# A change to a kernel

A Trainium2 kernel in Tile for eight cores. Each change is traced through the code before it is run; then its result is given, and at the end why.

## The inputs

From the reference program:

~~~python
kernel_name = 'mk_perceiver_d1_seqx_r2_c3dde8'
~~~

The reference program's inputs, by name, type and shape, before any split over the cores:

~~~text
x: bfloat16 [1, 512, 512]
ctx_768: bfloat16 [1, 8192, 384]
L0_xattn_Wq: bfloat16 [512, 512]
L0_xattn_bq: bfloat16 [512]
L0_xattn_Wk: bfloat16 [384, 512]
L0_xattn_bk: bfloat16 [512]
L0_xattn_Wv: bfloat16 [384, 512]
L0_xattn_bv: bfloat16 [512]
L0_xattn_W1: bfloat16 [512, 1024]
L0_xattn_b1: bfloat16 [1024]
L0_xattn_W2: bfloat16 [1024, 512]
L0_xattn_b2: bfloat16 [512]
L0_attn_Wqkv: bfloat16 [512, 1536]
L0_attn_Wout: bfloat16 [512, 512]
L0_ffn_w_gate: bfloat16 [1408, 512]
L0_ffn_w_up: bfloat16 [1408, 512]
L0_ffn_w_down: bfloat16 [512, 1408]
~~~

## The kernel

This version passes the check below. Parts that the changes do not touch are left out, as marked.

~~~python
import numpy as np
import concourse.bass as bass
from concourse import mybir
BF = mybir.dt.bfloat16
F32 = mybir.dt.float32
U32 = mybir.dt.uint32
AF = mybir.ActivationFunctionType
OP = mybir.AluOpType
AX = mybir.AxisListType
GROUPS = [list(range(8))]
MAGIC = 1.5 * 2.0**22
NEG = -1e30
L_MIN, L_MAX = 1e-20, 1e25
ISCALE = 1.0 / float(np.sqrt(32.0))
def input_shard_spec():
    A = ("core_a", "core_b", "hbm")
    return {
        "x": (None, A, None),
        "ctx_768": (None, A, None),
        "L0_ffn_w_gate": (A, None),
        "L0_ffn_w_up": (A, None),
        "L0_ffn_w_down": (A, None),
    }
def _bf16(a):
    import ml_dtypes
    return np.asarray(a, np.float32).astype(ml_dtypes.bfloat16)
def _tables():
# ... lines 28 to 30 left out
    pos = np.arange(512, dtype=np.float32)
    fr = theta[:, None] * pos[None, :]
    cos = np.cos(fr)
    sin = np.sin(fr) * np.where(d < 16, -1.0, 1.0)[:, None]
    rope = np.stack([cos, sin], 1).reshape(128, 2, 8, 64).transpose(2, 0, 1, 3)
    key = np.zeros((128, 4), np.int64)
    for c in range(4):
        key[:, c] = 4 * p + c
    q = np.arange(512).reshape(8, 64)
    dist = q[:, None, None, :] - key[None, :, :, None]
    mask = ((dist >= 0) & (dist <= 255)).astype(np.float32)
    d2 = q[:, :, None] - np.arange(512)[None, None, :]
    mask2 = np.where((d2 >= 0) & (d2 <= 255), 0.0, NEG).astype(np.float32)
    return np.ascontiguousarray(rope, dtype=np.float32), mask, mask2
def kernel(tc, ins, outs):
# ... lines 46 to 63 left out
    W = {k: ins["L0_xattn_" + k] for k in ("Wq", "bq", "Wk", "bk", "Wv", "bv", "W1", "b1", "W2", "b2")}
    wqkv_d, wout_d = ins["L0_attn_Wqkv"], ins["L0_attn_Wout"]
    wg_d, wu_d, wd_d = ins["L0_ffn_w_gate"], ins["L0_ffn_w_up"], ins["L0_ffn_w_down"]
    V, S, G, T = nc.vector, nc.scalar, nc.gpsimd, nc.tensor
    ET = mybir.EngineType
    sb = tc.alloc_tile_pool(name="sb", bufs=1)
    p1 = tc.alloc_tile_pool(name="p1", bufs=1)
    EARLY = {
# ... lines 72 to 74 left out
    def tile(shape, dt, name):
        pool = p1 if name in EARLY else pools.get("late", sb)
        return pool.tile(shape, dt, name=name)
    def after(d, w):
        tc.add_manual_dep(
            d.ins, w.ins.name, mybir.DependencyInfo(mybir.DependencyClass.Sync, mybir.DependencyReason.DATA),
            reason="order",
        )
        return d
    man = tc.manual_schedule(engines={ET.PE, ET.Activation, ET.DVE, ET.SP})
    man.__enter__()
    xs = tile([128, 256], BF, "xs")
    nc.sync.dma_start(out=xs[0:64, :], in_=x_d[:, 0:256])
    nc.scalar.dma_start(out=xs[64:128, :], in_=x_d[:, 256:512])
    consts = tile([128, 384], BF, "consts")
    pair = tile([128, 128], F32, "pair")
    G.dma_start(out=pair[:], in_=pair_d[:, :])
    G.dma_start(out=consts[:], in_=consts_d[:, :])
    ident = consts[:, 0:128]
    sel = consts[:, 128:384].rearrange("p (t r) -> p t r", t=4)
    ctx = tile([128, 8, 384], BF, "ctx")
    ctx_v = ctx_d.rearrange("(p t) c -> p t c", t=8)
    wk = tile([128, 3, 512], BF, "wk")
    wq = tile([128, 4, 512], BF, "wq")
    wv = tile([128, 3, 512], BF, "wv")
    bias = tile([8, 128], BF, "bias")
    bv = tile([128, 512], BF, "bv")
    nc.sync.dma_start(out=ctx[:, 0:4, :], in_=ctx_v[:, 0:4, :])
    nc.sync.dma_start(out=bias[0:4, :], in_=W["bq"].rearrange("(g p) -> g p", p=128))
    nc.sync.dma_start(out=bias[4:8, :], in_=W["bk"].rearrange("(g p) -> g p", p=128))
    nc.sync.dma_start(out=wk[:], in_=W["Wk"].rearrange("(k p) n -> p k n", p=128))
    nc.sync.dma_start(out=wq[:], in_=W["Wq"].rearrange("(k p) n -> p k n", p=128))
    nc.sync.dma_start(out=ctx[:, 4:8, :], in_=ctx_v[:, 4:8, :])
    nc.sync.dma_start(out=wv[:], in_=W["Wv"].rearrange("(k p) n -> p k n", p=128))
    nc.sync.dma_start(out=bv[:], in_=W["bv"][:].unsqueeze(0).broadcast_to([128, 512]))
    pid = nc.sync.partition_id()
    warm = tile([128, 1], F32, "warm")
    nhalf = tile([128, 1], F32, "nhalf")
    V.memset(nhalf[:], -0.5)
    S.activation(warm[:], nhalf[:], AF.Exp)
    VV = tile([128, 8, 16, 33], BF, "VV")
    ones = tile([128, 64], BF, "ones")
    inv512 = tile([128, 128], BF, "inv512")
    psM = tc.alloc_tile_pool(name="psM", bufs=1, space=bass.MemoryType.PSUM)
    psO = tc.alloc_tile_pool(name="psO", bufs=1, space=bass.MemoryType.PSUM)
    psP = tc.alloc_tile_pool(name="psP", bufs=1, space=bass.MemoryType.PSUM)
    def pm(name="pm"):
        return psM.tile([128, 512], F32, name=name, tag="m")
    def pp(i):
        return psP.tile([128, 512], F32, name=f"pp{i}", tag=f"p{i}")
    def heat(ps, n, cols=512):
        for _ in range(n):
            T.matmul(ps[:, 0:cols], lhsT=hot[:, 0:128], rhs=hot[:, 0:cols], start=True, stop=True)
    hot = tile([128, 512], BF, "hot")
    V.memset(hot[:], 0.5)
    heat(pm(), 8)
    ctxT = tile([128, 3, 1024], BF, "ctxT")
    KT = tile([128, 4, 1024], BF, "KT")
    def k_mm(ps, g, n, k):
        T.matmul(
            ps, lhsT=wk[:, k, 128 * g : 128 * g + 128], rhs=ctxT[:, k, 512 * n : 512 * n + 512],
            start=(k == 0), stop=(k == 2),
        )
    def k_ev(ps, g, n):
        V.tensor_scalar(
            out=KT[:, g, 512 * n : 512 * n + 512], in0=ps, scalar1=biasT[:, 4 + g : 5 + g], scalar2=None, op0=OP.add
        )
    def k_proj(ps, g, n):
        for k in range(3):
            k_mm(ps, g, n, k)
        k_ev(ps, g, n)
    def k_ev_act(ps, g, n):
        S.activation(
            KT[:, g, 512 * n : 512 * n + 512], ps, AF.Identity, bias=biasT[:, 4 + g : 5 + g]
        )
    def ctx_T(i, p0, mid=None):
        pks = [pp((p0 + k) % 6) for k in range(3)]
        for k in range(3):
            for t in range(4):
                T.matmul(
                    pks[k][:, 128 * t : 128 * t + 128], lhsT=ctx[:, 4 * i + t, 128 * k : 128 * k + 128], rhs=ident,
                    start=True, stop=True,
                )
            if k == 1 and mid is V:
                V.tensor_copy(ctxT[:, k, 512 * i : 512 * i + 512], pks[k][:])
            else:
                S.copy(out=ctxT[:, k, 512 * i : 512 * i + 512], in_=pks[k][:])
    st1 = tile([128, 6], F32, "st1")
    mv1 = tile([128, 2], F32, "mv1")
    V.bn_stats(out=st1[:], in_=xs[:])
    V.bn_aggr(out=mv1[:], in_=st1[:])
    V.scalar_tensor_tensor(
        out=mv1[:, 1:2], in0=mv1[:, 0:1], scalar=mv1[:, 0:1], in1=mv1[:, 1:2], op0=OP.mult, op1=OP.add
    )
    ps = pm()
# ... lines 170 to 173 left out
    ms1 = tile([128, 2], F32, "ms1")
    V.tensor_scalar(out=ms1[:], in0=ps[:, 0:2], scalar1=256.0, scalar2=None, op0=OP.mult)
    nv1 = tile([128, 2], F32, "nv1")
    V.tensor_tensor(out=nv1[:, 0:1], in0=ms1[:, 0:1], in1=ms1[:, 0:1], op=OP.mult)
    V.scalar_tensor_tensor(
        out=nv1[:, 1:2], in0=ms1[:, 1:2], scalar=1e-5, in1=nv1[:, 0:1], op0=OP.add, op1=OP.subtract
# ... lines 180 to 182 left out
    ln1 = tile([128, 256], BF, "ln1")
    V.tensor_scalar(out=ln1[:], in0=xs[:], scalar1=ms1[:, 0:1], scalar2=rs1[:], op0=OP.subtract, op1=OP.mult)
    biasT = tile([128, 8], F32, "biasT")
    k0 = pp(4)
# ... lines 187 to 214 left out
    xsc = tile([128, 256], F32, "xsc")
    V.tensor_scalar(out=xsc[:], in0=xs[:], scalar1=ms1[:, 0:1], scalar2=None, op0=OP.subtract)
    qT = tile([128, 4, 8, 64], BF, "qT")
    with tc.collective(replica_groups=GROUPS, shared_outs=[qT[:]], sems=1) as cc:
# ... lines 219 to 221 left out
        cc.wait_inc(cc.sems[0], n, acquire=[qT[:]])
    def load(name, shape, src, dt=BF, dst=lambda t: t[:], eng=nc.sync):
        t = tile(shape, dt, name)
        return t, eng.dma_start(out=dst(t), in_=src)
    gu = tile([128, 3, 512], BF, "gu")
    G.memset(gu[96:128, 2, :], 0.0)
    for o, i_ in ((gu[:, 0, :], wg_d[0:128, :]), (gu[0:48, 1, :], wg_d[128:176, :]), (gu[48:128, 1, :], wu_d[0:80, :]), (gu[0:96, 2, :], wu_d[80:176, :])):
        after(nc.sync.dma_start(out=o, in_=i_), q_done)
    dn = tile([128, 704], BF, "dn")
    for h in range(2):
        after(nc.sync.dma_start(out=dn[64 * h : 64 * h + 64, :], in_=wd_d[:, 704 * h : 704 * h + 704]), q_done)
    w1, _ = load("w1", [128, 4, 1024], W["W1"].rearrange("(k p) n -> p k n", p=128))
    wqkv, _ = load("wqkv", [128, 4, 1536], wqkv_d.rearrange("(k p) n -> p k n", p=128))
    w2 = tile([128, 8, 2, 257], BF, "w2")
    for h in range(2):
        nc.sync.dma_start(out=w2[:, :, h, 0:256], in_=W["W2"].rearrange("(k p) n -> p k n", p=128)[:, :, 256 * h : 256 * h + 256])
    b1r, _ = load("b1r", [1, 1024], W["b1"][:].unsqueeze(0))
    b2r = tile([1, 2, 257], BF, "b2r")
    nc.sync.dma_start(out=b2r[:, :, 0:256], in_=W["b2"].rearrange("(o h c) -> o h c", o=1, h=2))
    mask, _ = load(
        "mask", [128, 4, 64], mask_d[bass.ds(pid, 1), :].rearrange("o (p f) -> (o p) f", p=128),
        dst=lambda t: t[:].rearrange("p c q -> p (c q)"),
    )
    rope, _ = load(
        "rope", [128, 2, 64], rope_d[bass.ds(pid, 1), :].rearrange("o (p f) -> (o p) f", p=128), dt=F32,
        dst=lambda t: t[:].rearrange("p c q -> p (c q)"),
    )
    wout = tile([128, 4, 2, 257], BF, "wout")
    for h in range(2):
        nc.sync.dma_start(out=wout[:, :, h, 0:256], in_=wout_d.rearrange("(k p) n -> p k n", p=128)[:, :, 256 * h : 256 * h + 256])
    k2, k3 = pp(2), pm()
    for g, kk in ((2, k2), (3, k3)):
        for k in range(3):
            k_mm(kk[:], g, 0, k)
        k_ev(kk[:], g, 0)
    ctx_T(1, 3, V)
    k0 = psO.tile([128, 512], F32, name="k0o", tag="o")
    k_proj(k0[:], 0, 1)
    def fp4(src, dst, n, tag, pool, f_eng=None, floor=1e-12, cuts=None, steps=False):
        nb = n // 16
        am = pool.tile([128, nb], F32, name="am" + tag, tag="am" + tag)[:]
        sc = pool.tile([128, nb], F32, name="sc" + tag, tag="sc" + tag)[:]
        rc = pool.tile([128, nb], F32, name="rc" + tag, tag="rc" + tag)[:]
        if cuts is None:
            cuts, dst = (0, n), [dst]
        parts = list(zip(cuts[:-1], cuts[1:]))
        xns, ees = [
            [pool.tile([128, b - a], F32, name=f"{w}{tag}_{a}", tag=f"{w}{tag}_{a}")[:] for a, b in parts]
            for w in ("xn", "ee")
        ]
        b3 = lambda a: a.rearrange("p (b e) -> p b e", e=16)
        bc = lambda t, p: t[:, p[0] // 16 : p[1] // 16].unsqueeze(2).broadcast_to([128, (p[1] - p[0]) // 16, 16])
        V.tensor_reduce(out=am, in_=b3(src), axis=AX.X, op=OP.max, apply_absolute_value=True)
        yield
        V.tensor_scalar(out=sc, in0=am, scalar1=1.0 / 6.0, scalar2=floor, op0=OP.mult, op1=OP.max)
        if steps:
            yield
        V.reciprocal(out=rc, in_=sc)
        if steps:
            yield
        V.tensor_scalar(out=rc, in0=rc, scalar1=1.0 - 2.0**-22, scalar2=None, op0=OP.mult)
        yield
        for xn, p in zip(xns, parts):
            V.tensor_tensor(out=b3(xn), in0=b3(src[:, p[0] : p[1]]), in1=bc(rc, p), op=OP.mult)
        yield
        for xn, ee in zip(xns, ees):
            V.tensor_scalar(
                out=ee.bitcast(U32), in0=xn.bitcast(U32), scalar1=0x7F800000, scalar2=None, op0=OP.bitwise_and
            )
        if steps:
            yield
        for ee in ees:
            V.tensor_scalar(out=ee, in0=ee, scalar1=1.0, scalar2=MAGIC, op0=OP.max, op1=OP.mult)
        yield
        e = f_eng or V
        for xn, ee in zip(xns, ees):
            e.tensor_tensor(out=xn, in0=xn, in1=ee, op=OP.add)
        if e is V:
            yield
        for xn, ee in zip(xns, ees):
            e.tensor_tensor(out=xn, in0=xn, in1=ee, op=OP.subtract)
        if e is V:
            yield
        for xn, d, p in zip(xns, dst, parts):
            e.tensor_tensor(out=b3(d[:]), in0=b3(xn), in1=bc(sc, p), op=OP.mult)
        yield
    def run(g):
        for _ in g:
            pass
    def v_steps(h0, nh, t0, cut):
        ps = pm()
        pv = ps[:, 0 : 4 * 32 * nh].rearrange("p (t c) -> p t c", t=4)
        for i in range(4):
            for k in range(3):
                T.matmul(
                    pv[:, i, :], lhsT=ctxT[:, k, 128 * (t0 + i) : 128 * (t0 + i) + 128],
                    rhs=wv[:, k, 32 * h0 : 32 * (h0 + nh)], start=(k == 0), stop=(k == 2),
                )
            if i == 3:
                V.tensor_tensor(
# ... lines 322 to 326 left out
            if i % cut == cut - 1:
                yield
    def k_steps(g, n):
        ps = pm()
        for k in range(3):
            k_mm(ps[:], g, n, k)
            if k == 2:
                k_ev(ps[:], g, n)
            yield
    guq = tile([128, 3, 512], BF, "guq")
    dnq = tile([128, 704], BF, "dnq")
# ... lines 338 to 342 left out
    def q_steps():
        for i in range(3):
            yield from fp4(gu[:, i, :], guq[:, i, :], 512, "w", pP, f_eng=G)
        for h in range(2):
            yield from fp4(dn[:, 352 * h : 352 * h + 352], dnq[:, 352 * h : 352 * h + 352], 352, "d", pP, f_eng=G)
    wsum = tile([128, 16], F32, "wsum")
    ones_c = tile([128, 1], F32, "ones_c")
    eps5 = tile([128, 1], F32, "eps5")
    eps29 = tile([128, 1], F32, "eps29")
    G.memset(ones_c[:], 1.0)
    G.memset(eps5[:], 1e-5)
    G.memset(eps29[:], 1e-29)
    def mean_steps():
        for m in range(8):
            V.tensor_reduce(out=wsum[:, m : m + 1], in_=w2[:, m, :, 0:256], axis=AX.XY, op=OP.add)
            yield
        for m in range(4):
            V.tensor_reduce(out=wsum[:, 8 + m : 9 + m], in_=wout[:, m, :, 0:256], axis=AX.XY, op=OP.add)
            yield
        V.tensor_reduce(out=wsum[0:1, 12:13], in_=b2r[:, :, 0:256], axis=AX.XY, op=OP.add)
        for h in range(2):
            V.tensor_scalar(out=w2[:, :, h, 256], in0=wsum[:, 0:8], scalar1=1.0 / 512, scalar2=None, op0=OP.mult)
            V.tensor_scalar(out=wout[:, :, h, 256], in0=wsum[:, 8:12], scalar1=1.0 / 512, scalar2=None, op0=OP.mult)
            V.tensor_scalar(out=b2r[:, h, 256:257], in0=wsum[0:1, 12:13], scalar1=1.0 / 512, scalar2=None, op0=OP.mult)
        yield
    def gt_steps(i):
        ps = pm()
        pv = ps[:].rearrange("p (k c) -> p k c", k=4)
        for k in range(4):
            T.matmul(pv[:, k, :], lhsT=guq[:, i, 128 * k : 128 * k + 128], rhs=ident, start=True, stop=True)
        w = 128 if i < 2 else 96
        V.tensor_copy(guT[:, :, 128 * i : 128 * i + w], pv[:, :, 0:w])
        yield
    def dt_steps(j):
        ps = pm()
        pv = ps[:].rearrange("p (k c) -> p k c", k=4)
        for i in range(3):
            b = 3 * j + i
            w = 128 if b < 5 else 64
            T.matmul(pv[0:w, i, :], lhsT=dnq[:, 128 * b : 128 * b + w], rhs=ident, start=True, stop=True)
        m = 3 if j == 0 else 2
        V.tensor_copy(dnT[:, 3 * j : 3 * j + m, :], pv[:, 0:m, :])
        if j:
            V.tensor_copy(dnT[0:64, 5, :], pv[0:64, 2, :])
        yield
    def bcast(dst, src):
        with tc.collective(replica_groups=GROUPS, shared_outs=[dst[:]], sems=1) as cc:
            n = cc.remote_dma_broadcast_einops(
                dst[:].rearrange("p r k c -> p r (k c)"), src[:].rearrange("p k c -> p (k c)"),
                remote_sem=cc.sems[0], repeat="R p f -> S p R f",
            )
            cc.wait_inc(cc.sems[0], n, acquire=[dst[:]])
    GH = [(0, 3), (3, 3), (6, 3), (9, 3), (12, 3), (15, 1)]
    recvs = {}
# ... lines 397 to 400 left out
    def exchange(gi, o_ps, pP):
        h0, nh = GH[gi]
        ol = pP.tile([128, 4, nh, 33], BF, name="ol", tag="ol")
        V.tensor_copy(ol[:].rearrange("p t h f -> p (t h f)"), o_ps[:, 0 : 132 * nh])
        recvs[gi] = recv = tile([128, 4 * nh * 33], BF, f"recv{gi}")
        with tc.collective(replica_groups=GROUPS, shared_outs=[recv[:]], sems=1) as cc:
            n = cc.remote_dma_broadcast_einops(
                recv[:], ol[:].rearrange("p t h f -> p (t h f)"), remote_sem=cc.sems[0],
                rearrange="R (S p) f -> S (R p) f",
            )
            cc.wait_inc(cc.sems[0], n, acquire=[recv[:]])
    def receive(gi, ps):
        h0, nh = GH[gi]
        rv = recvs[gi][:].rearrange("p (t f) -> p t f", t=4)
        for qt in range(4):
            T.matmul(ps[0:64, 0 : nh * 33], lhsT=sel[:, qt, :], rhs=rv[:, qt, :], start=(qt == 0), stop=(qt == 3))
        pv = ps[0:64, 0 : nh * 33].rearrange("p (h f) -> p h f", f=33)
        V.reciprocal(out=rcl[:, h0 : h0 + nh], in_=pv[:, :, 32])
        V.tensor_copy(lall[:, h0 : h0 + nh], pv[:, :, 32])
        V.tensor_tensor(
            out=attn[:, 32 * h0 : 32 * (h0 + nh)].rearrange("p (h d) -> p h d", d=32), in0=pv[:, :, 0:32],
            in1=rcl[:, h0 : h0 + nh].unsqueeze(2).broadcast_to([64, nh, 32]), op=OP.mult,
        )
    def flip(ps, c0, w):
        p0 = c0 % 128
        T.matmul(
            ps[p0 : p0 + w, 448:512], lhsT=attn[:, c0 : c0 + w], rhs=ident[0:64, 0:64], start=True, stop=True,
        )
        V.tensor_copy(attnT[p0 : p0 + w, c0 // 128, :], ps[p0 : p0 + w, 448:512])
    def recv_steps(gi):
        ps = pm()
        receive(gi, ps)
        yield
        if gi > 0:
            flip(ps, 128 * (gi - 1), 128)
            yield
    def col(fn, *a):
        fn(*a)
        yield
    units = [(g, [(3 * g + i, t) for i in range(3)]) for g in range(5) for t in range(8)]
    units += [(5, [(15, t) for t in ts]) for ts in ((0, 1, 2), (3, 4, 5), (6, 7))]
    NU = len(units)
    bg = {i: [] for i in range(NU)}
    def step(it):
        next(it, None)
    VS = lambda g, t0: (v_steps(3 * g, 3 if g < 4 else 4, t0, 2), 2)
    KS = lambda g, n: (k_steps(g, n), 3)
    def act(fn, *a):
        fn(*a)
        yield
    def lay(u, counts, items):
        flat = [it for it, n in items for _ in range(n)]
        for c in counts:
            for _ in range(c):
                if flat:
                    bg[u].append((step, flat.pop(0)))
            u += 1
        assert not flat
    lay(
        0, [1] * 16,
        [VS(0, 4), KS(1, 1), VS(1, 0), VS(1, 4), KS(2, 1), VS(2, 0), VS(2, 4)],
    )
    lay(
        16, [1, 1, 1, 1, 1, 1, 1, 2, 1, 1, 1, 1, 1, 1, 2, 2, 1, 1, 1, 1],
        [(recv_steps(0), 1), VS(3, 0), VS(3, 4), (gt_steps(0), 1), (gt_steps(1), 1), (gt_steps(2), 1),
         (act(bcast, wgu, guT), 1), (recv_steps(1), 2), KS(3, 1), (dt_steps(0), 1), (dt_steps(1), 1),
         (act(bcast, wdn, dnT), 1), VS(4, 0), VS(4, 4), (recv_steps(2), 2)],
    )
    lay(38, [1, 1], [(recv_steps(3), 2)])
    for i in (36, 37):
        bg[i].append((lambda it: heat(pm(), 1), None))
    qs = q_steps()
    ms = mean_steps()
    for i in range(3, 31):
        bg[i] += [(step, qs)]
    for i in range(24, 39):
        bg[i] += [(step, ms)]
    def s_unit(i):
        g, prs = units[i]
        s_ps = psS.tile([128, 3, 512], F32, name="s_ps", tag="s")
        for c, (h, t) in enumerate(prs):
            j, blk = h % 4, h // 4
            T.matmul(
                s_ps[:, c, :], lhsT=KT[32 * j : 32 * j + 32, blk, 128 * t : 128 * t + 128],
                rhs=qT[32 * j : 32 * j + 32, blk].rearrange("p r q -> p (r q)"), start=True, stop=True,
            )
        return s_ps
    psP.release()
    psS = tc.alloc_tile_pool(name="psS", bufs=2, space=bass.MemoryType.PSUM, reuse_waits="tile")
    pP = tc.alloc_tile_pool(name="pP", bufs=3)
    spend = {0: s_unit(0), 1: s_unit(1)}
    run(v_steps(0, 3, 0, 4))
    o_ps = None
    for i in range(NU):
        g, prs = units[i]
        first = i == 0 or units[i - 1][0] != g
        last = i == NU - 1 or units[i + 1][0] != g
        nc_ = len(prs)
        s_ps = spend.pop(i)
        pt = pP.tile([128, 3, 512], BF, name="pt", tag="pt")
# ... lines 501 to 506 left out
        if first:
            o_ps = psO.tile([128, 512], F32, name="o_ps", tag="o")
        h0, nh = GH[g]
        ov = o_ps[:, 0 : 132 * nh].rearrange("p (t h f) -> p t h f", t=4, f=33)
        for c, (h, t) in enumerate(prs):
            for qt in range(4):
# ... lines 513 to 516 left out
                )
        if not last and i < NU - 2:
            w = 512 - 132 * nh
            for _ in range(3 if nh == 3 else 1):
                T.matmul(
                    o_ps[:, 132 * nh : 512], lhsT=hot[:, 0:128], rhs=hot[:, 0:w], start=False, stop=False,
                    skip_group_check=True,
                )
# ... lines 525 to 539 left out
    def slow_attention():
        sl = tc.alloc_tile_pool(name="sl", bufs=1)
        sl2 = tc.alloc_tile_pool(name="sl2", bufs=2)
        px = tc.alloc_tile_pool(name="px", bufs=2, space=bass.MemoryType.PSUM)
        py = tc.alloc_tile_pool(name="py", bufs=1, space=bass.MemoryType.PSUM)
        pools["late"] = sl
        mx = sl.tile([128, 128, 2], F32, name="mx")
        V.memset(mx[:], 0.0)
        for h in range(16):
            j, blk = h % 4, h // 4
            for qt in range(4):
                for n in range(2):
                    ps = py.tile([128, 512], F32, name="mps", tag="o")
# ... lines 553 to 556 left out
                    c = 32 * j + 4 * blk + qt
                    V.tensor_reduce(out=mx[:, c, n : n + 1], in_=ps[:], axis=AX.X, op=OP.max)
        mloc = sl.tile([128, 128], F32, name="mloc")
        V.tensor_reduce(out=mloc[:], in_=mx[:], axis=AX.X, op=OP.max)
        mall = sl.tile([128, 8, 128], F32, name="mall")
        with tc.collective(replica_groups=GROUPS, shared_outs=[mall[:]], sems=1) as cc:
            n = cc.remote_dma_broadcast_einops(mall[:], mloc[:], remote_sem=cc.sems[0], repeat="R p f -> S p R f")
            cc.wait_inc(cc.sems[0], n, acquire=[mall[:]])
        mneg = sl.tile([128, 128], BF, name="mneg")
        V.tensor_reduce(out=mloc[:], in_=mall[:].rearrange("p r c -> p c r"), axis=AX.X, op=OP.max)
        V.tensor_scalar(out=mneg[:], in0=mloc[:], scalar1=-1.0, scalar2=None, op0=OP.mult)
        ps = py.tile([128, 512], F32, name="mps", tag="o")
        T.matmul(ps[:, 0:128], lhsT=mneg[:], rhs=ident, start=True, stop=True)
        mT = sl.tile([128, 128], BF, name="mT")
        V.tensor_copy(mT[:], ps[:, 0:128])
        for g, (h0, nh) in enumerate(GH):
            o_ps = py.tile([128, 512], F32, name="o_ps", tag="o")
            ov = o_ps[:, 0 : 132 * nh].rearrange("p (t h f) -> p t h f", t=4, f=33)
            for t in range(8):
                s_ps = px.tile([128, 3, 512], F32, name="s_ps", tag="s")
                for c in range(nh):
                    j, blk = (h0 + c) % 4, (h0 + c) // 4
                    rows = slice(32 * j, 32 * j + 32)
                    T.matmul(
                        s_ps[:, c, :], lhsT=KT[rows, blk, 128 * t : 128 * t + 128],
                        rhs=qT[rows, blk].rearrange("p r q -> p (r q)"), start=True, stop=False, skip_group_check=True,
                    )
                    for qt in range(4):
                        r = 32 * j + 4 * blk + qt
                        T.matmul(
                            s_ps[:, c, 128 * qt : 128 * qt + 128], lhsT=ident[rows, r : r + 1].broadcast_to([32, 128]),
                            rhs=mT[rows, :], start=False, stop=(qt == 3), skip_group_check=True,
                        )
                pt = sl2.tile([128, 3, 512], BF, name="pt", tag="pt")
                S.activation(
                    pt[:, 0:nh].rearrange("p a q -> p (a q)"), s_ps[:, 0:nh].rearrange("p a q -> p (a q)"), AF.Exp,
                    scale=ISCALE,
                )
                for c in range(nh):
                    for qt in range(4):
                        T.matmul(
                            ov[:, qt, c, :], lhsT=pt[:, c, qt:512:4], rhs=VV[:, t, h0 + c, :],
                            start=(t == 0 and c == 0 and qt == 0), stop=(t == 7 and qt == 3), skip_group_check=True,
                        )
            exchange(g, o_ps, sl2)
            rps = py.tile([128, 512], F32, name="rps", tag="o")
            receive(g, rps)
            for c0, w in {1: ((0, 128),), 2: ((128, 128),), 3: ((256, 128),), 4: ((384, 96),), 5: ((480, 32),)}.get(g, ()):
                flip(rps, c0, w)
        pools.pop("late")
        py.release()
        px.release()
        sl2.release()
        sl.release()
    flag = {}
    def tail(slow):
        pools["late"] = late = tc.alloc_tile_pool(name="late", bufs=1, reuse_waits="tile")
        psT = tc.alloc_tile_pool(name="psT", bufs=1, space=bass.MemoryType.PSUM, reuse_waits="tile")
        def bank(i):
            return psT.tile([128, 512], F32, name=f"bank{i}", tag=f"a{i}")
        def duo(i):
            return psT.tile([128, 2, 512], F32, name=f"duo{i}", tag=f"c{i}")
        a0, a1, c0, c1 = bank(0), bank(1), duo(0), duo(1)
        h_ps = [bank(2), bank(3)]
        S.activation(warm[:], ones_c[:], AF.Ln)
        if not slow:
            receive(4, c1[:, 0, :])
        for m in range(8):
            T.matmul(
                h_ps[m // 4][:, 64 * (m % 4) : 64 * (m % 4) + 64], lhsT=b1r[:, 128 * m : 128 * m + 128], rhs=ones[0:1, :],
                start=(m % 4 == 0), stop=False, skip_group_check=True,
            )
        def ff1(g, r0=0, r1=128):
            for m in range(8):
                T.matmul(
                    h_ps[m // 4][:, 64 * (m % 4) : 64 * (m % 4) + 64], lhsT=w1[r0:r1, g, 128 * m : 128 * m + 128],
                    rhs=attnT[r0:r1, g, :], start=False, stop=(r1 == 128 and g == 3), skip_group_check=True,
                )
        ff1(0)
        ff1(1)
        if not slow:
            flip(c1[:, 0, :], 384, 96)
        ff1(2)
        if not slow:
            receive(5, a0[:])
            ff1(3, 0, 96)
            heat(c0[:, 1, :], 1)
            flip(a1[:], 480, 32)
        heat(c0[:, 1, :], 1)
        ff1(3, 0 if slow else 96, 128)
        hT = [tile([128, 4, 64], BF, f"hT{i}") for i in range(2)]
        V.tensor_scalar(
            out=hT[0][:].rearrange("p m q -> p (m q)"), in0=h_ps[0][:, 0:256], scalar1=0.0, scalar2=None, op0=OP.max
        )
        S.activation(hT[1][:].rearrange("p m q -> p (m q)"), h_ps[1][:, 0:256], AF.Relu)
        def row_matmul(ps, pairs, start=True, stop=True):
            n = len(pairs)
            for i, (l, r) in enumerate(pairs):
                for h in range(2):
                    T.matmul(
                        ps[64 * h : 64 * h + 64, :], lhsT=l, rhs=r(h), start=(start and i == 0), stop=(stop and i == n - 1)
                    )
        heat(c0[:, 1, :], 1)
        y_ps = c0[:, 0, :]
        row_matmul(
            y_ps[:, 0:257],
            [(ones[0:1, :], lambda h: b2r[:, h, :])]
            + [(hT[m // 4][:, m % 4, :], lambda h, m=m: w2[:, m, h, :]) for m in range(8)],
        )
        def halves_T(src, dst, pss):
            for b in range(2):
                T.matmul(pss[b][:, 0:128], lhsT=src[b], rhs=ident, start=True, stop=True)
            V.tensor_copy(dst[0][:], pss[0][:, 0:128].rearrange("p (h q) -> p h q", h=2))
            S.copy(out=dst[1][:], in_=pss[1][:, 0:128].rearrange("p (h q) -> p h q", h=2))
        def centred(ps, base, dst):
            V.scalar_tensor_tensor(
                out=dst, in0=ps[:, 0:256], scalar=ps[:, 256:257], in1=base, op0=OP.subtract, op1=OP.add
            )
        heat(a0, 3)
        x1c = tile([128, 256], BF, "x1c")
        centred(y_ps, xsc[:], x1c[:])
# ... lines 678 to 680 left out
        xsq = [tile([128, 2, 64], BF, f"xsq{b}") for b in range(2)]
        V.tensor_tensor(out=xsq[0][:], in0=x1T[0][:], in1=x1T[0][:], op=OP.mult)
        V.tensor_tensor(out=xsq[1][:], in0=x1T[1][:], in1=x1T[1][:], op=OP.mult)
        def qk_mm(dst, m, ws=(0, 1)):
            for w, src in ((w, (wqkv, wsw)[w]) for w in ws):
                for mi in range(2):
                    for k in (0, 2, 1, 3):
                        T.matmul(
                            dst[:, 128 * w + 64 * mi : 128 * w + 64 * mi + 64],
                            lhsT=src[:, k, 128 * (m + mi) : 128 * (m + mi) + 128], rhs=xT(k),
                            start=(k == 0), stop=(k == 3),
                        )
# ... lines 693 to 696 left out
        def rot(src, table, dst):
            sv = src[:, 0:256].rearrange("p (w m q) -> p w m q", w=2, m=2)
            r = late.tile([128, 2, 2, 64], F32, name="r", tag=f"r{len(rots) % 2}")
            rots.append(r)
            V.tensor_tensor(
                out=r[:], in0=sv, in1=table[:].unsqueeze(2).broadcast_to([128, 2, 2, 64]), op=OP.mult
            )
            return lambda: V.tensor_tensor(out=dst[:], in0=r[:, 0], in1=r[:, 1], op=OP.add)
        kq = [bank(1), bank(2)]
        var = bank(3)
# ... lines 707 to 716 left out
        rown = tile([64, 1], F32, "rown")
        S.activation(lnv[:, 0:64], var[:, 0:64], AF.Ln, bias=eps5[:])
        S.activation(lnv[0:64, 64:65], var[0:64, 64:65], AF.Ln, bias=eps5[0:64])
        S.activation(rinv[:], lnv[:, 0:64], AF.Exp, scale=-0.5)
        S.activation(rown[:], lnv[0:64, 64:65], AF.Exp, scale=-0.5)
        kt = [late.tile([128, 2, 64], F32, name=f"kt{i}", tag=f"kt{i}") for i in range(2)]
        rb = rinv[:].unsqueeze(1).broadcast_to([128, 2, 64])
        adds = [rot(kq[0], rope, kt[0]), rot(kq[1], rope, kt[1])]
        for i in range(2):
            adds[i]()
            V.tensor_tensor(out=kown[i][:], in0=kt[i][:], in1=rb, op=OP.mult)
        G.tensor_tensor(out=trope[:], in0=rope[:], in1=rb, op=OP.mult)
        q0, q1 = bank(0), psT.tile([128, 512], F32, name="q1", tag="a1")
        qk_mm(q0, 0)
# ... lines 731 to 758 left out
        adds[1]()
        heat(var, 7)
        x1 = tile([128, 256], F32, "x1")
        V.tensor_tensor(out=x1[:], in0=y_ps[:, 0:256], in1=xs[:], op=OP.add)
# ... lines 763 to 773 left out
        if slow:
# ... lines 775 to 777 left out
            V.tensor_scalar(
                out=mkn[:], in0=mask[:].rearrange("p c q -> p (c q)"), scalar1=1.0, scalar2=-NEG, op0=OP.subtract,
                op1=OP.mult,
            )
            m2 = tile([64, 128], F32, "m2")
            V.memset(m2[:], 0.0)
            for h in range(16):
# ... lines 785 to 790 left out
                ms = late.tile([64, 512], F32, name="ms", tag="ms")
                V.tensor_tensor(out=ms[:], in0=ps[0:64, :], in1=mk2[:], op=OP.add)
                V.tensor_reduce(out=m2[:, 32 * j + g : 32 * j + g + 1], in_=ms[:], axis=AX.X, op=OP.max)
            m2n = tile([64, 128], BF, "m2n")
            V.tensor_scalar(out=m2n[:], in0=m2[:], scalar1=-1.0, scalar2=None, op0=OP.mult)
            ps = bank(0)
            T.matmul(ps[:, 0:64], lhsT=m2n[:], rhs=ident[0:64, 0:64], start=True, stop=True)
            m2T = tile([128, 64], BF, "m2T")
            V.tensor_copy(m2T[:], ps[:, 0:64])
        def s2_mm(j):
            s2[j] = duo(j % 2)
            sv = s2[j][:].rearrange("p b (g c q) -> p (b g) c q", g=2, c=4)
            for g in range(4):
                for c in range(4):
                    T.matmul(
                        sv[:, g, c, :],
                        lhsT=kall[g // 2][32 * j : 32 * j + 32, g % 2].rearrange("p r q -> p (r q)")[:, c : 512 : 4],
                        rhs=qs2[g // 2][32 * j : 32 * j + 32, g % 2, :], start=True, stop=not slow,
                    )
                    if slow:
                        T.matmul(
                            sv[:, g, c, :],
                            lhsT=ident[32 * j : 32 * j + 32, 32 * j + g : 32 * j + g + 1].broadcast_to([32, 128]),
                            rhs=m2T[32 * j : 32 * j + 32, :], start=False, stop=True,
                        )
        def pv2_mm(j):
            for g in range(4):
                hp, b = g % 2, g // 2
                for c in range(4):
                    T.matmul(
                        o2v[j // 2][64 * hp : 64 * hp + 64, b, j % 2, :], lhsT=P2[j][:, g, c, :],
                        rhs=vall[:, c, 4 * g + j, :], start=(b == 0 and j % 2 == 0 and c == 0),
                        stop=(b == 1 and j % 2 == 1 and c == 3), skip_group_check=True,
                    )
        def fin2(j0, nj):
            js = slice(j0, j0 + nj)
            ov = o2v[j0 // 2]
            V.reciprocal(out=rl2[:, :, js], in_=ov[:, :, :, 32])
            V.tensor_copy(l2s[:, :, js], ov[:, :, :, 32])
            V.tensor_tensor(
                out=at2[:].rearrange("p b (j d) -> p b j d", d=32)[:, :, js, :], in0=ov[:, :, :, 0:32],
                in1=rl2[:, :, js].unsqueeze(3).broadcast_to([128, 2, nj, 32]), op=OP.mult,
            )
        def at2_T(b, t_ps):
            T.matmul(t_ps[:, 0:128], lhsT=at2[:, b, :], rhs=ident, start=True, stop=True)
            if b:
                S.copy(out=at2T[b][:].rearrange("p h q -> p (h q)"), in_=t_ps[:, 0:128])
            else:
                V.tensor_copy(at2T[b][:].rearrange("p h q -> p (h q)"), t_ps[:, 0:128])
        def wout_mm(b):
            row_matmul(
                z_ps[:, 0:257],
                [(at2T[b][:, hp, :], lambda h, g=2 * b + hp: wout[:, g, h, :]) for hp in range(2)],
                start=(b == 0), stop=(b == 1),
            )
        def mask_mul(j):
            V.tensor_tensor(
                out=P2[j][:].rearrange("p g c q -> p g (c q)"), in0=P2[j][:].rearrange("p g c q -> p g (c q)"),
                in1=mask[:].rearrange("p c q -> p (c q)").unsqueeze(1).broadcast_to([128, 4, 256]), op=OP.mult,
            )
        def exp2(j):
            if slow:
                sm = late.tile([128, 1024], F32, name="sm", tag="sm")
                V.tensor_tensor(
                    out=sm[:].rearrange("p (g f) -> p g f", g=4), in0=s2[j][:].rearrange("p b (g f) -> p (b g) f", g=2),
                    in1=mkn[:].unsqueeze(1).broadcast_to([128, 4, 256]), op=OP.add,
                )
                S.activation(P2[j][:].rearrange("p g c q -> p (g c q)"), sm[:], AF.Exp, scale=ISCALE)
                return
            S.activation(
                P2[j][:].rearrange("p g c q -> p (g c q)"), s2[j][:].rearrange("p b f -> p (b f)"), AF.Exp, scale=ISCALE
            )
        s2_mm(0)
        exp2(0)
        s2_mm(1)
        heat(hb, 4)
        exp2(1)
        mask_mul(0)
# ... lines 869 to 872 left out
        exp2(3)
        S.activation(warm[:], ones_c[:], AF.Sqrt)
        pv2_mm(0)
        pv2_mm(1)
        heat(hb, 1)
        mask_mul(2)
        pv2_mm(2)
        heat(hb, 2)
        mask_mul(3)
        fin2(0, 2)
        pv2_mm(3)
        heat(hb, 1)
        fin2(2, 2)
        at2_T(0, bank(0))
        at2_T(1, duo(0)[:, 0, :])
        wout_mm(0)
        wout_mm(1)
        heat(bank(0), 4)
        x2c = tile([128, 256], F32, "x2c")
        centred(z_ps, x1c32[:], x2c[:])
        sq3 = tile([128, 256], F32, "sq3")
        s23 = tile([128, 1], F32, "s23")
        S.activation(sq3[:], x2c[:], AF.Square, accum_out=s23[:])
        vp = psT.tile([128, 512], F32, name="vp", tag="a2")
        T.matmul(vp[:, 0:1], lhsT=pair[:], rhs=s23[:], start=True, stop=True)
        sd3 = tile([128, 2], F32, "sd3")
        S.activation(sd3[:, 0:1], vp[:, 0:1], AF.Sqrt, bias=eps29[:], scale=1e-24)
        S.activation(sd3[:, 1:2], vp[:, 0:1], AF.Sqrt, bias=eps5[:])
        S.activation(warm[:], ones_c[:], AF.Silu)
        rs3 = tile([128, 1], F32, "rs3")
        x2 = tile([128, 256], F32, "x2")
        xq = [tile([128, 128], BF, f"xq{b}") for b in range(2)]
        fx = fp4(x2c[:], xq, 256, "x", late, floor=sd3[:, 0:1], cuts=(0, 128, 256))
        next(fx)
        V.tensor_tensor(out=x2[:], in0=z_ps[:, 0:256], in1=x1[:], op=OP.add)
        next(fx)
        def send_flags():
            gd = tile([128, 2, 24], F32, "gd")
            G.memset(gd[:], 1.0)
            for src, dst in ((l2s[:].rearrange("p b j -> p (b j)"), gd[:, :, 16:24]), (lall[:], gd[0:64, :, 0:16])):
                V.tensor_scalar(out=dst[:, 0], in0=src, scalar1=L_MIN, scalar2=None, op0=OP.is_ge)
                V.tensor_scalar(out=dst[:, 1], in0=src, scalar1=L_MAX, scalar2=None, op0=OP.is_le)
            fl = tile([128, 1], F32, "fl")
            V.tensor_reduce(out=fl[:], in_=gd[:], axis=AX.XY, op=OP.min)
            fall = tile([128, 8], F32, "fall")
            with tc.collective(replica_groups=GROUPS, shared_outs=[fall[:]], sems=1) as cc:
                n = cc.remote_dma_broadcast_einops(
                    fall[:], fl[:], remote_sem=cc.sems[0], repeat="R p f -> S p (R f)",
                )
                cc.wait_inc(cc.sems[0], n, acquire=[fall[:]])
            return fall
        run(fx)
        V.reciprocal(out=rs3[:], in_=sd3[:, 1:2])
        psT.release()
        psU = tc.alloc_tile_pool(name="psU", bufs=1, space=bass.MemoryType.PSUM, reuse_waits="tile")
        def bank8(i):
            return psU.tile([128, 512], F32, name=f"u{i}", tag=f"u{i}")
        heat(bank8(7), 12)
        xqT = [tile([128, 2, 64], BF, f"xqT{b}") for b in range(2)]
        halves_T([xq[b][:] for b in range(2)], xqT, [bank8(0), bank8(6)])
        qT3 = lambda k: xqT[k % 2][:, k // 2, :]
        hq = [tile([128, w], BF, f"hq{i}") for i, w in enumerate((352, 160, 192))]
        blk = [[(0, 0, 128)], [(0, 128, 128)], [(0, 256, 96), (1, 0, 32)], [(1, 32, 128)], [(2, 0, 128)], [(2, 128, 64)]]
        hqT = [tile([128, 2, 64], BF, f"hqT{b}") for b in range(6)]
        d_ps = bank8(1)
        g2, u2 = [bank8(2), bank8(4)], [bank8(3), bank8(5)]
        tps = [bank8(6), bank8(7), bank8(0)]
        def ht(b, eng):
            w = 128 if b < 5 else 64
            ps = (tps + g2 + u2)[(0, 1, 2, 3, 4, 5)[b]][:, 0:128]
            p0 = 0
            for i, a, n in blk[b]:
                T.matmul(ps[p0 : p0 + n], lhsT=hq[i][:, a : a + n], rhs=ident, start=True, stop=True)
                p0 += n
            o = hqT[b][0:w].rearrange("p h q -> p (h q)")
            if eng is V:
                V.tensor_copy(o, ps[0:w])
            else:
                S.copy(out=o, in_=ps[0:w])
        def down(b):
            kb = 128 if b < 5 else 64
            row_matmul(
                d_ps[:, 0:256],
                [
                    (hqT[b][0:kb, h, :], lambda oh, h=h: wdn[0:kb, 4 * oh : 4 * oh + 4, b, 64 * h : 64 * h + 64])
                    for h in range(2)
                ],
                start=(b == 0), stop=(b == 5),
            )
        def gate_up(c):
            for gu_i, dst in ((0, g2[c]), (1, u2[c])):
                for i, k in enumerate((0, 2, 1, 3)):
                    for h in range(2):
                        r0 = 4 * h + 2 * c
                        T.matmul(
                            dst[64 * h : 64 * h + 64, 0:352], lhsT=qT3(k),
                            rhs=wgu[:, r0 : r0 + 2, k, 176 * gu_i : 176 * gu_i + 176], start=(i == 0), stop=(i == 3),
                        )
            sg = late.tile([128, 352], F32, name=f"sg{c}", tag=f"sg{c}")
            S.activation(sg[:], g2[c][:, 0:352], AF.Silu, scale=rs3[:])
            return sg
        def act_h(c, sg):
            hh = late.tile([128, 352], F32, name=f"hh{c}", tag=f"hh{c}")
            V.scalar_tensor_tensor(
                out=hh[:], in0=u2[c][:, 0:352], scalar=rs3[:], in1=sg[:], op0=OP.mult, op1=OP.mult
            )
            if c == 0:
                return fp4(hh[:], hq[0][:], 352, "h0", late, f_eng=G, steps=True)
            return fp4(hh[:], hq[1:], 352, "h1", late, cuts=(0, 160, 352), steps=True)
        sgs = [gate_up(0), gate_up(1)]
        if not slow:
            fall = send_flags()
        heat(tps[0], 3)
        f0 = act_h(0, sgs[0])
        next(f0)
        next(f0)
        next(f0)
        f1 = act_h(1, sgs[1])
        next(f0)
        next(f0)
        next(f1)
        next(f0)
        next(f1)
        next(f0)
        next(f1)
        next(f1)
        run(f0)
        if not slow:
            f_ps = u2[1]
            T.matmul(f_ps[0:1, 400:408], lhsT=ones_c[:], rhs=fall[:], start=True, stop=True)
            fmin = tile([1, 1], F32, "fmin")
            fint = tile([1, 1], mybir.dt.int32, "fint")
        heat(tps[2], 12)
        run(f1)
        if not slow:
            V.tensor_reduce(out=fmin[:], in_=f_ps[0:1, 400:408], axis=AX.X, op=OP.min)
            V.tensor_scalar(out=fint[:], in0=fmin[:], scalar1=127.5, scalar2=None, op0=OP.is_lt)
        for b in range(6):
            ht(b, V if b % 2 else S)
        for b in range(6):
            down(b)
        yo = tile([128, 256], BF, "yo")
        V.tensor_tensor(out=yo[:], in0=d_ps[:, 0:256], in1=x2[:], op=OP.add)
        yall = tile([128, 8, 256], BF, "yall")
        if not slow:
            flag["value"] = nc.values_load(fint[0:1, 0:1], min_val=0, max_val=1)
        with tc.collective(replica_groups=GROUPS, shared_outs=[yall[:]], sems=2) as cc:
# ... lines 1020 to 1028 left out
        for h in range(2):
            eng = nc.sync if h == 0 else nc.scalar
            eng.dma_start(
                out=out[0][:, 256 * h : 256 * h + 256].rearrange("(r p) c -> p r c", p=64),
# ... lines 1033 to 1044 left out
~~~

## The check

Each version is built for the chip and then run in the instruction-level simulator with its race detector on. The run must end, and the outputs must be finite and agree with the reference within bounds. A version can fail by a data race, a semaphore race, a deadlock, NaN or inf, wrong values, a read of memory that it has not written, or a refusal by the build. The simulator fills memory that was never written with NaN and refuses most reads of bytes that still belong to an earlier tile. Tile gives a tile its slot at its first write; tiles of one tag take their slots in the order in which the code first writes them, while other ready work may be reordered; a deadlock over slots is found when the kernel is built.

## Change 1, to the kernel above

~~~diff
--- before.py
+++ after.py
@@ -111,6 +111,7 @@
     warm = tile([128, 1], F32, "warm")
     nhalf = tile([128, 1], F32, "nhalf")
     V.memset(nhalf[:], -0.5)
+    S.preload_act_table_set("natural_log_exp_and_others")
     S.activation(warm[:], nhalf[:], AF.Exp)
     VV = tile([128, 8, 16, 33], BF, "VV")
     ones = tile([128, 64], BF, "ones")
@@ -257,7 +258,7 @@
     ctx_T(1, 3, V)
     k0 = psO.tile([128, 512], F32, name="k0o", tag="o")
     k_proj(k0[:], 0, 1)
-    def fp4(src, dst, n, tag, pool, f_eng=None, floor=1e-12, cuts=None, steps=False):
+    def fp4(src, dst, n, tag, pool, f_eng=None, floor=1e-12, cuts=None, steps=False, rfloor=None):
         nb = n // 16
         am = pool.tile([128, nb], F32, name="am" + tag, tag="am" + tag)[:]
         sc = pool.tile([128, nb], F32, name="sc" + tag, tag="sc" + tag)[:]
@@ -273,13 +274,18 @@
         bc = lambda t, p: t[:, p[0] // 16 : p[1] // 16].unsqueeze(2).broadcast_to([128, (p[1] - p[0]) // 16, 16])
         V.tensor_reduce(out=am, in_=b3(src), axis=AX.X, op=OP.max, apply_absolute_value=True)
         yield
-        V.tensor_scalar(out=sc, in0=am, scalar1=1.0 / 6.0, scalar2=floor, op0=OP.mult, op1=OP.max)
+        fl0 = floor if rfloor is None else 1e-30
+        V.tensor_scalar(out=sc, in0=am, scalar1=1.0 / 6.0, scalar2=fl0, op0=OP.mult, op1=OP.max)
         if steps:
             yield
         V.reciprocal(out=rc, in_=sc)
         if steps:
             yield
-        V.tensor_scalar(out=rc, in0=rc, scalar1=1.0 - 2.0**-22, scalar2=None, op0=OP.mult)
+        if rfloor is None:
+            V.tensor_scalar(out=rc, in0=rc, scalar1=1.0 - 2.0**-22, scalar2=None, op0=OP.mult)
+        else:
+            yield
+            V.tensor_scalar(out=rc, in0=rc, scalar1=rfloor, scalar2=1.0 - 2.0**-22, op0=OP.min, op1=OP.mult)
         yield
         for xn, p in zip(xns, parts):
             V.tensor_tensor(out=b3(xn), in0=b3(src[:, p[0] : p[1]]), in1=bc(rc, p), op=OP.mult)
@@ -288,6 +294,8 @@
             V.tensor_scalar(
                 out=ee.bitcast(U32), in0=xn.bitcast(U32), scalar1=0x7F800000, scalar2=None, op0=OP.bitwise_and
             )
+        if rfloor is not None:
+            V.tensor_scalar(out=sc, in0=sc, scalar1=floor, scalar2=None, op0=OP.max)
         if steps:
             yield
         for ee in ees:
@@ -467,7 +475,7 @@
          (act(bcast, wdn, dnT), 1), VS(4, 0), VS(4, 4), (recv_steps(2), 2)],
     )
     lay(38, [1, 1], [(recv_steps(3), 2)])
-    for i in (36, 37):
+    for i in (36, 37, 39, 39, 40, 40):
         bg[i].append((lambda it: heat(pm(), 1), None))
     qs = q_steps()
     ms = mean_steps()
@@ -618,7 +626,7 @@
             return psT.tile([128, 2, 512], F32, name=f"duo{i}", tag=f"c{i}")
         a0, a1, c0, c1 = bank(0), bank(1), duo(0), duo(1)
         h_ps = [bank(2), bank(3)]
-        S.activation(warm[:], ones_c[:], AF.Ln)
+        heat(c0[:, 1, :], 1)
         if not slow:
             receive(4, c1[:, 0, :])
         for m in range(8):
@@ -633,11 +641,14 @@
                     rhs=attnT[r0:r1, g, :], start=False, stop=(r1 == 128 and g == 3), skip_group_check=True,
                 )
         ff1(0)
+        heat(c0[:, 1, :], 1)
         ff1(1)
+        heat(c0[:, 1, :], 1)
         if not slow:
             flip(c1[:, 0, :], 384, 96)
         ff1(2)
         if not slow:
+            heat(c0[:, 1, :], 1)
             receive(5, a0[:])
             ff1(3, 0, 96)
             heat(c0[:, 1, :], 1)
@@ -902,10 +913,12 @@
         rs3 = tile([128, 1], F32, "rs3")
         x2 = tile([128, 256], F32, "x2")
         xq = [tile([128, 128], BF, f"xq{b}") for b in range(2)]
-        fx = fp4(x2c[:], xq, 256, "x", late, floor=sd3[:, 0:1], cuts=(0, 128, 256))
+        rfl = tile([128, 1], F32, "rfl")
+        fx = fp4(x2c[:], xq, 256, "x", late, floor=sd3[:, 0:1], cuts=(0, 128, 256), rfloor=rfl[:])
+        next(fx)
         next(fx)
         V.tensor_tensor(out=x2[:], in0=z_ps[:, 0:256], in1=x1[:], op=OP.add)
-        next(fx)
+        V.reciprocal(out=rfl[:], in_=sd3[:, 0:1])
         def send_flags():
             gd = tile([128, 2, 24], F32, "gd")
             G.memset(gd[:], 1.0)
~~~

### Trace

**Step 1. The hunks in order.**
1. `S.preload_act_table_set("natural_log_exp_and_others")` on ScalarE before the first Exp; no tile.
2. `fp4` gains `rfloor=None`.
3. `fp4`: floor becomes `fl0`; with `rfloor` there is one more `yield`, and `rc` is clamped by a min.
4. `fp4`: with `rfloor`, `sc` is raised to `floor` after the exponent mask.
5. `bg[39]` and `bg[40]` get two heats each; psM, tag "m", one slot.
6. `warm` with `AF.Ln` goes; a heat into `c0[:, 1, :]` (psT, tag c0) takes its place.
7. Three more heats into `c0[:, 1, :]` around `ff1` and `receive(5, ...)`.
8. New tile `rfl` [128,1] F32 in the late pool; the caller now does two `next(fx)`, then `x2`, then the reciprocal into `rfl`.

**Step 2. Table preload.** Could a later function meet the wrong set? After it come Exp, Identity, Copy, then in the tail Relu, Ln, Exp, Square, and Sqrt and Silu. The Trainium skill, "ScalarE: Activation LUTs", lists `natural_log_exp_and_others` as holding exp and ln, and says cheap functions are in every set and that a compiler pass loads a set before every activation that needs one. So the removed `AF.Ln` warm-up only prefetched a table. `lnv` is still computed by its own lines, `S.activation(lnv[:, 0:64], var[:, 0:64], AF.Ln, bias=eps5[:])`. How the builder takes this call is not printed; the set name matches. Nothing in the dataflow hangs on it.

**Step 3. What the removed Ln line carried.** It wrote `warm` and read `ones_c`. Is `warm` read anywhere in the printed lines? It appears only as an output. `ones_c` is written by `G.memset(ones_c[:], 1.0)`, and its later readers (`S.activation(warm[:], ones_c[:], AF.Sqrt)`, `S.activation(warm[:], ones_c[:], AF.Silu)`, the flag matmul) take their own dependence through tile tracking. No wait is lost that another instruction needs.

**Step 4. The generator count for the x call.** `steps=False`, `f_eng=None`, `rfloor=rfl[:]`.
First `next`: `am` reduce. Second `next`: `sc = max(am/6, 1e-30)`, `rc = 1/sc`, stop at the new `yield`. Then `x2`, then `V.reciprocal(out=rfl[:], in_=sd3[:, 0:1])`. `run(fx)` resumes at `rc = min(rc, rfl) * (1 - 2^-22)`.
Is `rfl` read before it is written? Had the extra yield been missing, the min would have run in the second `next`, ahead of the reciprocal. The line `else:` / `yield` stands before the min, so the write precedes the read.

**Step 5. Other callers.** `q_steps` and `act_h` leave `rfloor` at None: `fl0 = floor`, the multiply is the old one, and no yield is added. The interleaving of `f0` and `f1` keeps its counts. The 28 steps of `qs` in units 3 to 30 also keep their meaning. Closed.

**Step 6. Values.** Does min of reciprocals equal the reciprocal of the max? For am/6 above the floor, `rc = 1/sc` is below 1/floor, and min leaves it. Below the floor, min gives 1/floor. For an all-zero block `sc = 1e-30`, so `rc = 1e30`, inside fp32. `sd3[:, 0]` is the square root of at least about 1e-29, near 3e-15, so `rfl` is at most about 3e14: finite. Then `xn = 0 * finite = 0`; no NaN arises.
Is `sc` still 1e-30 when it scales the result? `V.tensor_scalar(out=sc, in0=sc, scalar1=floor, ..., op0=OP.max)` comes before the final `in1=bc(sc, p), op=OP.mult`, and after `V.reciprocal(out=rc, in_=sc)`. Both parts, 0 to 128 and 128 to 256, read the raised `sc`. The product agrees with the old form to rounding.

**Step 7. Operands.** `rfl[:]` and `sd3[:, 0:1]` are [128,1] F32 pointer scalars; the other scalar of the min line is an immediate. The Trainium skill, "VectorE: DVE Perf Modes", allows a scalar as immediate or as a per-partition [P,1] operand. All operands are F32 in SBUF from partition 0. Legal.

**Step 8. Order of VectorE against ScalarE.** Could the new reciprocal close a cycle? It waits for the Sqrt into `sd3[:, 0:1]`, which waits for `vp`, from `s23`, from `x2c`. `centred(z_ps, x1c32[:], x2c[:])` stands earlier in VectorE's program. All waits point backward in program order. `rfl` costs a few bytes per partition.

**Step 9. Heats in units 39 and 40.** `lay(38, [1, 1], [(recv_steps(3), 2)])` puts `receive` in unit 38 and `flip` in unit 39, both on one psM tile. Could a heat take the single "m" slot between them? The heats are appended after `lay`, so `bg[39]` is flip, heat, heat. The `mean` steps reach only unit 38. In unit 38 nothing appended calls `pm()`. So the first new heat waits for the copy `V.tensor_copy(attnT[...], ps[...448:512])`, an earlier VectorE instruction; the next three wait only on PE. Units number 40 + 3 = 43, so `bg[40]` exists. The loop that calls the entries is left out; the new entries have the form of units 36 and 37, a function and None, the function taking one argument.

**Step 10. Heats on c0.** `c0[:, 1, :]` is [128, 512], 2 KiB, one bank; `y_ps = c0[:, 0, :]` is the other bank of the duo. Does a heat's `start=True` clear bits of an open group? The Trainium skill's PSUM page limits that clear to the output's bank and quadrants. `h_ps` accumulates in tags a2 and a3, `receive(4)` uses c1, `receive(5)` a0, `flip` a1. None shares `c0` bank 1. `y_ps` starts after all of these heats.

The first write of `c0` now precedes that of `c1`. Could this turn slot order into a deadlock? The tags differ, with one slot each: four banks plus two duos make eight. The next tile of tag c0 is `s2[0] = duo(0)`, first written much later. The new first write waits for old owners of those banks, whose readers stand earlier in program order. In the slow branch the three unconditional heats meet the same tags.

**Step 11. PSUM collision.** Is any engine reading `c0` bank 1 while PE heats it? No printed line reads `c0[:, 1, :]` as this tile, and reads of `y_ps` touch bank 0. The heats are full-row matmuls on one in-order engine, so no two row tiles meet. `hot` was filled by `V.memset(hot[:], 0.5)` and is already used by tail heats. Closed.

**Step 12. Weighing.** No fault was found. The riskiest new access is the read of `rfl` in the min, closed by the added `yield` with the reciprocal before `run(fx)`. Next is the psM heat in unit 39, closed by its being appended after `lay(38, ...)`. What remains is how the builder handles the preload call. The forecast is that the version will pass.

Verdict before the run: it passes the check (chance of passing: 88 in 100).

### Result

The version passed the check.

## Why change 1 passed

A near version deadlocked:

~~~text
concourse.bass_interp.DeadlockException: Deadlock detected!
Tile pm_1497 (needed by I-1498, InstMatmult from kernel.py::128) is waiting for a slot of tag 'm' of pool 'psM' (bufs=1); all of that tag's slots are held by pm_1489.
If the tiles on a line above must be live at the same time, raise bufs= for their tag or give some of them another tag.
Core 0, ins I-1502, InstMatmult from kernel.py::491 deadlocked waiting for instruction I-1498, InstMatmult from kernel.py::128 to start in instruction I-1502
Core 0, ins I-1503, InstMatmult from kernel.py::491 deadlocked waiting for instruction I-1502, InstMatmult from kernel.py::491 to start in instruction I-1503
[cut]
~~~

From that version to this one:

~~~diff
--- before.py
+++ after.py
@@ -476,5 +476,5 @@
     )
     lay(38, [1, 1], [(recv_steps(3), 2)])
-    for i in (36, 37, 38, 39, 39, 40, 40):
+    for i in (36, 37, 39, 39, 40, 40):
         bg[i].append((lambda it: heat(pm(), 1), None))
     qs = q_steps()
~~~

The easiest place to break is the single psM slot: `pm()` allocates with `tag="m"` and the pool has `bufs=1`. `recv_steps(3)` holds one such tile across two units: `receive(gi, ps)` runs in unit 38 and `flip(ps, 128 * (gi - 1), 128)` in unit 39, laid by `lay(38, [1, 1], [(recv_steps(3), 2)])`.

The list `(36, 37, 39, 39, 40, 40)` leaves 38 out, and the heats are appended after that `lay`. Unit 39 is therefore flip, heat, heat, and the slot is free once flip's `V.tensor_copy` has read it.

The near version's list adds 38. Its heat then stands after `receive` and before `flip`. PE runs in the order written under `manual_schedule`, so the heat waits for the slot of a tile whose last uses, the flip matmul that writes it and the copy that reads it, come behind the heat. The message says so: `pm_1497`, needed by I-1498, waits for tag 'm', "all of that tag's slots are held by pm_1489", and later matmuls I-1502 and I-1503 wait behind I-1498. Counted from the line numbers of the first diff, kernel.py::128 is the matmul in `heat` and kernel.py::491 the one in `s_unit`, so `pm_1497` is a heat's tile. That `pm_1489` is the receive tile follows from the order of the code and from the one line that differs; the message does not name it so.

The deciding rule, one slot held until the last use of its tile, comes from the code and the message.

On a chip. No chip run of this version is shown, and a pass in the simulator leaves that open.

The trace in hindsight. The forecast was right. Step 9 decided it: it asked whether a heat could take the "m" slot between receive and flip, and closed this by the append after `lay` and by the absence of 38; the near version's deadlock confirms that mechanism. One detail of step 10 is inexact: it gives `flip` the tag a1, but `flip(c1[:, 0, :], 384, 96)` writes c1 and only `flip(a1[:], 480, 32)` writes a1. Its conclusion stands, since neither touches `c0` bank 1. The result settles the open builder doubt of step 2, since the build accepts the preload call, and shows that the left-out loop of step 9 takes the new entries. Step 10's claim that the next tile of tag c0 is `s2[0]` rested partly on left-out lines; the pass shows no slot deadlock there.

To carry over. When filler matmuls are added to a unit schedule that draws on a one-slot PSUM tag, list for each unit which tile of that tag is still to be used in a later unit, and check that no new tile is first written before that last use in program order.
